# A change to a kernel

A Trainium2 kernel in raw Bass. Each change is traced through the code before it is run; then its result is given, and at the end why.

## The inputs

From the reference program:

~~~python
kernel_name = 'mk_xattn_ffn_d1_seqx_r4_c6ec25'
~~~

The reference program's inputs, by name, type and shape:

~~~text
x: float32 [16, 128, 256]
ctx_1024: float32 [16, 128, 256]
L0_xattn_wqg: float32 [256]
L0_xattn_bqg: float32 [256]
L0_xattn_wkg: float32 [256]
L0_xattn_bkg: float32 [256]
L0_xattn_wvg: float32 [256]
L0_xattn_bvg: float32 [256]
L0_xattn_wql: float32 [256]
L0_xattn_bql: float32 [256]
L0_xattn_wkl: float32 [256]
L0_xattn_bkl: float32 [256]
L0_xattn_wvl: float32 [256]
L0_xattn_bvl: float32 [256]
L0_xattn_wp: float32 [256]
L0_xattn_bp: float32 [256]
L0_ffn_gate_w: float32 [256, 8]
L0_ffn_w1: float32 [8, 256, 1024]
L0_ffn_b1: float32 [8, 1024]
L0_ffn_w2: float32 [8, 1024, 256]
L0_ffn_b2: float32 [8, 256]
~~~

## The kernel

This version passes the check below. Parts that the changes do not touch are left out, as marked.

~~~python
from contextlib import ExitStack
import concourse.bass as bass
from concourse import mybir
ALU = mybir.AluOpType
ACT = mybir.ActivationFunctionType
AX = mybir.AxisListType
F32 = mybir.dt.float32
I32 = mybir.dt.int32
BF16 = mybir.dt.bfloat16
F16 = mybir.dt.float16
P = 128
EPS = 1e-5
BIG = 3.0e38
def after(eng, sem, value):
    if not isinstance(value, int) or value > 0:
        eng.wait_ge(sem, value)
def run_steps(eng, first, last, steady_from, steady_to, step):
    for i in range(first, steady_from):
        step(i, i)
    pairs = (steady_to - steady_from) // 2
    with eng.Fori(0, pairs) as pair:
        for u in range(2):
            step(pair * 2 + (steady_from + u), steady_from + u)
    for i in range(steady_from + 2 * pairs, last):
        step(i, i)
def xattn_moe_kernel(nc, x, ctx_in, wqg, bqg, wkg, bkg, wvg, bvg, wql, bql, wkl, bkl, wvl, bvl, wp, bp,
                     gate_w, w1, b1, w2, b2, out):
    T, _, D = x.shape
    E, _, F = w1.shape
    C = D // P
    FC = F // P
    NH = 4
    HD = D // NH
    TOKENS = T * P
    NB = 2 * TOKENS // P + E - 1
    ROWS = TOKENS + P
    SCALE = float(D) ** -0.5
    GROUPS = 4
    TG = T // GROUPS
    xn_dram = nc.dram_tensor("xn_rows", (ROWS, D + E), F32, kind="Internal").ap()
    acc_dram = nc.dram_tensor("acc_rows", (ROWS, D), F32, kind="Internal").ap()
    out_rows = out.rearrange("b s d -> (b s) d")
    with ExitStack() as ctx:
        def sb(name, shape, dt=F32):
            return ctx.enter_context(nc.sbuf_tensor(name, shape, dt))
        def sem(name):
            return ctx.enter_context(nc.semaphore(name))
        W1 = sb("W1", [P, E, C, F])
        W2 = sb("W2", [P, E, FC, D])
        X = sb("X", [P, T, D])
        XW = X[:, :, :].rearrange("p t d -> p (t d)")\
            .rearrange("p (n c f) -> p n c f", n=2, c=C)
        CX = sb("CX", [P, 2, NH, 2, HD])
        def carver(whole):
            used = [0]
            def piece(*shape):
                n = 1
                for s in shape:
                    n *= s
                a = whole[:, used[0]:used[0] + n]
                used[0] += n
                names = "abcd"[:len(shape)]
                return a.rearrange(f"p ({' '.join(names)}) -> p {' '.join(names)}", **dict(zip(names, shape)))
            return piece
        shared = sb("shared", [P, 30 * D])
        att = carver(shared)
        rout = carver(shared)
        exs = carver(shared)
        QW = att(2, D)
        QB = att(2, D)
        KW = att(2, D)
        KB = att(2, D)
        BP = att(D)
        ident = sb("ident", [P, P])
        ones = sb("ones", [P, P], BF16)
        notri = sb("notri", [P, P], BF16)
        vrows = sb("vrows", [NH * 2 + C, P])
        vcols = sb("vcols", [P, NH * 2 + C])
        b2rows = sb("b2rows", [E, D])
# ... lines 80 to 82 left out
        b1T = sb("b1T", [P, E * FC])
        GW = sb("GW", [P, C, E])
        half = sb("half", [P, 1])
# ... lines 86 to 95 left out
        rsum = sb("rsum", [P, 2, 4])
        rinv = sb("rinv", [P, 2, 4])
        rw = sb("rw", [P, 2, 4])
        aT = att(C, P)
        vT = att(2, NH, P)
        xn = sb("xn", [P, 2, D])
        xnT = sb("xnT", [P, C, P])
# ... lines 103 to 138 left out
        V = rout(2 * T * NB // 2)[:, :].bitcast(F16).rearrange("p (t b) -> p t b", b=NB)
# ... lines 140 to 143 left out
        gix = sb("gix", [P, 2], I32)
        six = sb("six", [P, 2], I32)
        XG = exs(2, D + E)
        XT = exs(2, C, P)
        hb = exs(FC, P)
        hT = exs(2, FC, P)
        Y = exs(2, D)
        B2 = sb("B2", [3, E, D], BF16)
        ones3 = sb("ones3", [3, P], BF16)
        ps = [ctx.enter_context(nc.psum_tensor(f"bank{n}", [P, 512], F32)) for n in range(8)]
# ... lines 154 to 159 left out
        pMisc = ps[6][:, T * E:3 * T * E]
        pTok = ps[7][:, 0:NB]
        pHT = [[ps[2 * n + m][:, :].rearrange("p (c n) -> p c n", n=P) for m in range(2)] for n in range(2)]
        pY = [ps[4][:, 0:D], ps[5][:, 0:D]]
        pGT = ps[6][:, 0:D].rearrange("p (c n) -> p c n", c=C)
        x_in = [sem(f"x_in{g}") for g in range(GROUPS)]
        c_in = [sem(f"c_in{n}") for n in range(2)]
        kc_in, qc_in, bp_in, v_in, w_in = sem("kc_in"), sem("qc_in"), sem("bp_in"), sem("v_in"), sem("w_in")
# ... lines 168 to 174 left out
        made = sem("made")
        zeroed = sem("zeroed")
        kscaled = sem("kscaled")
        vtr, vcopied = sem("vtr"), sem("vcopied")
        st1a, st1, rsa, rs_ok = sem("st1a"), sem("st1"), sem("rsa"), sem("rs_ok")
        qmul, q_ok, kmul, k_ok, xb_ok = sem("qmul"), sem("q_ok"), sem("kmul"), sem("k_ok"), sem("xb_ok")
        s_ok, max_ok, exp_ok, inv_ok, rw_ok, pr_ok = (sem("s_ok"), sem("max_ok"), sem("exp_ok"), sem("inv_ok"),
                                                      sem("rw_ok"), sem("pr_ok"))
# ... lines 183 to 191 left out
        comb_mul, comb_ok, comb_out, v_ok = sem("comb_mul"), sem("comb_ok"), sem("comb_out"), sem("v_ok")
        gix_ok, six_ok = sem("gix_ok"), sem("six_ok")
        xg_ok = [sem(f"xg_ok{n}") for n in range(2)]
        got_w = sem("got_w")
        gt_ok, gts_ok, h_ok, hb_ok, gelu_ok, y_ok, ys_ok, added = (
            sem("gt_ok"), sem("gts_ok"), sem("h_ok"), sem("hb_ok"), sem("gelu_ok"), sem("y_ok"), sem("ys_ok"),
            sem("added"))
        MADE = 14
        RS_FIRST = -3
        A_FIRST, A_LAST = -4, T + 4
        A_FROM, A_TO = 4, T - 4
        B_LAST = NB + 2
        B_FROM, B_TO = 3, NB - 2
        B_TO -= (B_TO - B_FROM) % 2
        assert (A_TO - A_FROM) % 2 == 0
        def tile_on(i):
            return not isinstance(i, int) or 0 <= i < T
        def block_on(i):
            return not isinstance(i, int) or 0 <= i < NB
        def group_loaded(eng, sems, t):
            if isinstance(t, int):
                eng.wait_ge(sems[t // TG], 16)
            else:
                for s in sems:
                    eng.wait_ge(s, 16)
        block = ctx.enter_context(nc.Block())
        @block.sync
        def _(sp):
            def load_group(dst, src, g, s):
                sp.dma_start(dst[:, g * TG:(g + 1) * TG, :],
                             src[g * TG:(g + 1) * TG].rearrange("t p d -> p t d")).then_inc(s, 16)
            def load_ctx(t, n):
                for r in range(2):
                    sp.dma_start(CX[:, n, :, r, :], ctx_in[bass.ds(t, 1)].rearrange("a p (h e) -> p (a h) e", e=HD))\
                      .then_inc(c_in[n], 16)
            load_group(X, x, 0, x_in[0])
            load_ctx(0, 0)
            for dst, srcs in ((KW, (wkg, wkl)), (KB, (bkg, bkl))):
                for n, src in enumerate(srcs):
                    sp.dma_start(dst[:, n, :], src.partition_broadcast(P)).then_inc(kc_in, 16)
            load_ctx(1, 1)
            load_group(X, x, 1, x_in[1])
            sp.dma_start(BP[:, :], bp.partition_broadcast(P)).then_inc(bp_in, 16)
            for g in range(2, GROUPS):
                load_group(X, x, g, x_in[g])
            sp.wait_ge(zeroed, 1)
            sp.dma_start(xn_dram[TOKENS:ROWS, :], pr.rearrange("p n a d -> p (n a d)")[:, 0:D + E]).then_inc(zero_out, 16)
            sp.dma_start(acc_dram[TOKENS:ROWS, :], pr[:, 0].rearrange("p a d -> p (a d)")).then_inc(zero_out, 16)
            def tiles(i, u):
                t = i + 4
                if tile_on(t) and not (isinstance(t, int) and t < 2):
                    sp.wait_ge(k_ok, t - 1)
                    sp.wait_ge(ct_ok, t - 1)
                    load_ctx(t, u % 2)
                t = i - 1
                if tile_on(t):
                    sp.wait_ge(x1_ok, t + 1)
                    sp.dma_start(acc_dram[bass.ds(t * P, P), :], X[:, bass.ds(t, 1), :].rearrange("p a d -> p (a d)"))\
                      .then_inc(x1_out, 16)
                t, n = i - 2, u % 2
                if tile_on(t):
                    sp.wait_ge(xn_ok, t + 1)
                    sp.dma_start(xn_dram[bass.ds(t * P, P), 0:D], xn[:, n, :]).then_inc(xn_out[n], 16)
                j = i
                if tile_on(j):
                    sp.dma_start(W1[:, :, :, :].rearrange("p e c f -> p (e c) f")[:, bass.ds(j, 1), :]
                                 .rearrange("p a f -> p (a f)"),
                                 w1.rearrange("e (c p) f -> (e c) p f", p=P)[bass.ds(j, 1)]
                                 .rearrange("a p f -> p (a f)")).then_inc(w_in, 16)
                    sp.dma_start(W2[:, :, :, :].rearrange("p e (h c) d -> p (e h) c d", h=2)[:, bass.ds(j, 1)]
                                 .rearrange("p a c d -> p (a c) d"),
                                 w2.rearrange("e (h c p) d -> (e h) p c d", h=2, p=P)[bass.ds(j, 1)]
                                 .rearrange("a p c d -> p (a c) d")).then_inc(w_in, 16)
            run_steps(sp, -2, T + 2, A_FROM, A_TO, tiles)
            sp.wait_ge(comb_ok, 1)
            sp.dma_start(xn_dram[0:TOKENS, D:D + E].rearrange("(t p) e -> p t e", p=P), comb).then_inc(comb_out, 16)
            sp.wait_ge(expert_ok, 1)
            sp.wait_ge(x1_out, 16 * T)
            sp.wait_ge(w_in, 16 * 2 * T)
            def stage(b, n):
                if block_on(b):
                    e = sp.value_load(expert[0:1, bass.ds(b, 1)], min_val=0, max_val=E - 1)
                    after(sp, h_ok, 2 * (b - 1))
                    if isinstance(b, int) and b == 1:
                        sp.wait_ge(xg_ok[0], 16)
                    sp.dma_start(XW[:, n], W1[:, bass.ds(e, 1)].rearrange("p a c f -> p (a c) f"))\
                      .then_inc(w1s_in[n], 16)
            run_steps(sp, 0, NB, B_FROM, B_TO, lambda i, u: stage(i, u % 2))
            TH = TG // 2
            sp.wait_ge(added, 16 * NB)
            for g in range(2 * GROUPS):
                rows = slice(g * TH * P, (g + 1) * TH * P)
                sp.dma_start(X[:, g * TH:(g + 1) * TH, :], acc_dram[rows, :].rearrange("(t p) d -> p t d", p=P))\
                  .then_inc(acc_in[g], 16)
            sp.wait_ge(res_out, 16 * 2 * GROUPS)
        @block.gpsimd
        def _(pool):
# ... lines 289 to 291 left out
            pool.memset(pr, 0.0).then_inc(zeroed, 1)
            pool.memset(half[:, :], -0.5).then_inc(made, 1)
            pool.memset(eps[:, :], EPS).then_inc(made, 1)
            pool.memset(ident[:, :], 0.0).then_inc(made, 1)
            pool.memset(ones[:, :], 1.0).then_inc(made, 1)
            pool.wait_ge(made, 4)
            pool.affine_select(out=ident[:, :], in_=ident[:, :], compare_op=ALU.not_equal, fill=1.0, base=0,
                               pattern=[[-1, P]], channel_multiplier=1).then_inc(made, 1)
            pool.memset(notri[:, :], 0.0).then_inc(zeroed, 1)
            pool.wait_ge(zeroed, 2)
            pool.affine_select(out=notri[:, :], in_=notri[:, :], compare_op=ALU.is_ge, fill=-1.0, base=-1,
                               pattern=[[1, P]], channel_multiplier=-1).then_inc(made, 1)
            pool.iota(iotaB128[:, :], pattern=[[P, NB]], base=0, channel_multiplier=0,
                      allow_small_or_imprecise_dtypes=True).then_inc(made, 1)
            pool.iota(iotaE[:, :], pattern=[[1, E]], base=-E, channel_multiplier=0,
                      allow_small_or_imprecise_dtypes=True).then_inc(made, 1)
            pool.iota(iotaB[:, :], pattern=[[1, NB]], base=0, channel_multiplier=0,
                      allow_small_or_imprecise_dtypes=True).then_inc(made, 1)
            pool.iota(iotaR[:, :], pattern=[[1, P]], base=0, channel_multiplier=0,
                      allow_small_or_imprecise_dtypes=True).then_inc(made, 1)
            pool.iota(tokid[:, :], pattern=[[P, T]], base=-TOKENS, channel_multiplier=1,
                      allow_small_or_imprecise_dtypes=True).then_inc(made, 1)
            pool.iota(slotno[:, :], pattern=[[0, 1]], base=0, channel_multiplier=1,
                      allow_small_or_imprecise_dtypes=True).then_inc(made, 1)
            pool.memset(onesE[:, :], 1.0).then_inc(made, 1)
            pool.memset(ones3[:, :], 1.0).then_inc(made, 1)
            pool.memset(segm[:, :, :], 1.0).then_inc(zeroed, 1)
            pool.wait_ge(zeroed, 3)
            pool.memset(segm[:, :, 0:1], 0.0).then_inc(zeroed, 1)
            def attention(i, u):
# ... lines 322 to 338 left out
                if tile_on(t):
# ... lines 340 to 343 left out
                    pool.tensor_tensor(k[:, n].rearrange("p g (h e) -> p g h e", e=HD), c,
                                       KW.rearrange("p g (h e) -> p g h e", e=HD), ALU.mult).then_inc(kmul, 1)
                    pool.wait_ge(kmul, t + 1)
                    pool.tensor_tensor(k[:, n], k[:, n], KB[:, :, :], ALU.add).then_inc(k_ok, 1)
                t = i
                if tile_on(t):
                    xt = X[:, bass.ds(t, 1), :].rearrange("p a d -> p (a d)")
                    pool.wait_ge(q_ok, t + 1)
                    pool.wait_ge(bp_in, 16)
                    pool.tensor_tensor(xt, xt, BP[:, :], ALU.add).then_inc(xb_ok, 1)
            run_steps(pool, A_FIRST, A_LAST, A_FROM, A_TO, attention)
            def by_expert(a):
                return a.rearrange("p (t o) -> p t o", o=1).broadcast_to([P, T, E])
            pool.wait_ge(w_ok, 2)
            pool.tensor_tensor(comb, mk[0], by_expert(wk2[:, 0, :]), ALU.mult).then_inc(comb_mul, 1)
            pool.tensor_tensor(combB, mk[1], by_expert(wk2[:, 1, :]), ALU.mult).then_inc(comb_mul, 1)
            pool.wait_ge(comb_mul, 2)
            pool.tensor_tensor(comb, comb, combB, ALU.add).then_inc(comb_ok, 1)
            for n in range(2):
                pool.wait_ge(ohb_ok, 1)
# ... lines 364 to 369 left out
            pool.wait_ge(xn_out[0], 16 * (T // 2))
            def experts(i, u):
                b, n = i + 2, u % 2
                if block_on(b):
                    after(pool, xg_ok[n], 8 * (b - n))
                    pool.tensor_copy(gix[:, n:n + 1], row_of[:, bass.ds(b, 1)]).then_inc(gix_ok, 1)
                    pool.wait_ge(xn_out[1], 16 * (T // 2))
                    pool.wait_ge(gix_ok, b + 1)
                    after(pool, gt_ok, b - 1)
                    after(pool, got_w, b - 1)
                    pool.sem_inc(waited_pool, 1)
                    pool.indirect_dma_start(out=XG[:, n, :], out_offset=None, in_=xn_dram,
                                            in_offset=bass.IndirectOffsetOnAxis(ap=gix[:, n:n + 1], axis=0))\
                        .then_inc(xg_ok[n], 16)
                b, n = i - 2, u % 2
                if block_on(b):
                    after(pool, added, 16 * b)
                    pool.tensor_copy(six[:, n:n + 1], row_of[:, bass.ds(b, 1)]).then_inc(six_ok, 1)
                    pool.wait_ge(x1_out, 16 * T)
                    pool.wait_ge(six_ok, b + 1)
                    pool.wait_ge(ys_ok, b + 1)
                    pool.sem_inc(waited_pool, 1)
                    pool.indirect_dma_start(out=acc_dram,
                                            out_offset=bass.IndirectOffsetOnAxis(ap=six[:, n:n + 1], axis=0),
                                            in_=Y[:, n, :], in_offset=None, compute_op=ALU.add,
                                            bounds_check=ROWS - 1, oob_is_err=True).then_inc(added, 16)
            run_steps(pool, -2, B_LAST, B_FROM, B_TO, experts)
        @block.scalar
        def _(act):
            for r, (wv, bv) in enumerate(((wvg, bvg), (wvl, bvl))):
                for m, src in enumerate((wv, bv)):
                    act.dma_start(vrows[m * NH:(m + 1) * NH, r * HD:(r + 1) * HD], src.rearrange("(h e) -> h e", e=HD))\
                       .then_inc(v_in, 16)
            act.dma_start(vrows[2 * NH:2 * NH + C, :], wp.rearrange("(c p) -> c p", p=P)).then_inc(v_in, 16)
            act.dma_start(b1rows[:, :], b1.rearrange("e (c p) -> (e c) p", p=P)).then_inc(v_in, 16)
            act.dma_start(GW[:, :, :], gate_w.rearrange("(c p) e -> p c e", p=P)).then_inc(v_in, 16)
            act.dma_start(b2rows[:, :], b2).then_inc(b2_in, 16)
            act.wait_ge(vtr, 2)
            act.activation(vcols[:, :], pMisc[:, 0:2 * NH + C], ACT.Copy).then_inc(vcopied, 1)
            act.activation(b1T[:, :], pMisc[:, 64:64 + E * FC], ACT.Copy).then_inc(vcopied, 1)
            act.wait_ge(vcopied, 2)
            act.activation(vcols[:, 2 * NH:], vcols[:, 2 * NH:], ACT.Copy, scale=2.0).then_inc(vcopied, 1)
            def attention(i, u):
                t = i - 1
                if tile_on(t):
                    act.wait_ge(at_ok, t + 1)
                    after(act, o_ok, t)
                    act.activation(aT, pAT, ACT.Copy).then_inc(as_ok, 1)
                t, n = i, u % 2
                if tile_on(t):
                    act.wait_ge(max_ok, t + 1)
                    after(act, pr_ok, t - 1)
                    for a in range(4):
                        act.activation(ex[:, n, a, :], pS[n][:, a // 2, a % 2, :], ACT.Exp, bias=nmax[:, n, a:a + 1],
                                       accum_out=rsum[:, n, a:a + 1]).then_inc(exp_ok, 1)
                t = i - 3
                if tile_on(t):
                    act.wait_ge(xt_ok, t + 1)
                    after(act, l_ok, t)
                    act.activation(xnT[:, :, :], pXT, ACT.Copy).then_inc(xts_ok, 1)
                t, n = i + 1, (u + 1) % 2
                if tile_on(t):
                    act.wait_ge(ct_ok, t + 1)
                    after(act, o_ok, t - 1)
                    for h in range(NH):
                        act.activation(vT[:, n, h, :], pCT[n][:, h, :], ACT.Identity,
                                       bias=vcols[:, NH + h:NH + h + 1], scale=vcols[:, h:h + 1]).then_inc(vt_ok, 1)
            run_steps(act, A_FIRST, A_LAST, A_FROM, A_TO, attention)
            act.wait_ge(b2_cut, 5)
            for r in range(3):
                act.dma_start(B2[r:r + 1, :, :], b2part[:, r, :]).then_inc(b2_placed, 16)
            act.wait_ge(gap_ok, 1)
            act.activation(ew, sel, ACT.Exp).then_inc(gate_exp, 1)
            def experts(i, u):
                b, n = i, u % 2
                if block_on(b):
                    after(act, y_ok, b - 1)
                    for m in range(2):
                        act.wait_ge(hb_ok, 2 * b + (m + 1))
                        act.activation(hT[:, n, 4 * m:4 * m + 4, :], hb[:, 4 * m:4 * m + 4, :], ACT.Gelu)\
                           .then_inc(gelu_ok, 1)
            run_steps(act, 0, B_LAST, B_FROM, B_TO, experts)
            TH = TG // 2
            for g in range(2 * GROUPS):
                rows = slice(g * TH * P, (g + 1) * TH * P)
                act.wait_ge(acc_in[g], 16)
                act.dma_start(out_rows[rows, :].rearrange("(t p) d -> p t d", p=P), X[:, g * TH:(g + 1) * TH, :])\
                   .then_inc(res_out, 16)
        @block.vector
        def _(dve):
            dve.wait_ge(kc_in, 16 * 4)
            dve.tensor_scalar(KW[:, :, :], KW[:, :, :], SCALE, None, ALU.mult).then_inc(kscaled, 1)
            dve.tensor_scalar(KB[:, :, :], KB[:, :, :], SCALE, None, ALU.mult).then_inc(kscaled, 1)
            def attention(i, u):
                t, n = i, u % 2
                if tile_on(t):
# ... lines 466 to 505 left out
                if tile_on(t):
# ... lines 507 to 515 left out
                    dve.tensor_tensor(pr[:, n], ex[:, n],
                                      rw[:, n, :].rearrange("p (a b) -> p a b", b=1).broadcast_to([P, 4, HD]),
                                      ALU.mult).then_inc(pr_ok, 1)
                t, n = i - 1, u % 2
                if tile_on(t):
                    xt = X[:, bass.ds(t, 1), :].rearrange("p a d -> p (a d)")
                    dve.wait_ge(xb_ok, t + 1)
                    dve.wait_ge(o_ok, t + 1)
                    dve.tensor_tensor(xt, pO, xt, ALU.add).then_inc(x1_ok, 1)
                    dve.wait_ge(x1_ok, t + 1)
                    after(dve, st2, t)
# ... lines 527 to 530 left out
                    after(dve, rsa, t + (1 - RS_FIRST))
                    dve.sem_inc(waited_dve, 1)
                    dve.bn_aggr(mv[:, n, 1, :], st6[:, 1, :]).then_inc(st2, 1)
            run_steps(dve, A_FIRST, A_LAST, A_FROM, A_TO, attention)
            dve.wait_ge(b2_in, 16)
            cuts = [0]
            def cut(ins):
                ins.then_inc(b2_cut, 1)
                cuts[0] += 1
                dve.wait_ge(b2_cut, cuts[0])
# ... lines 541 to 546 left out
            def chain(ins):
                ins.then_inc(route, 1)
                steps[0] += 1
                dve.wait_ge(route, steps[0])
            def over_e(a):
                return a.rearrange("p (t o) -> p t o", o=1).broadcast_to([P, T, E])
# ... lines 553 to 601 left out
            for h in range(N2 // 4):
                dve.tensor_tensor(ohR[:, 4 * h:4 * h + 4, :],
                                  iotaR[:, :].rearrange("p (o s) -> p o s", o=1).broadcast_to([P, 4, P]),
                                  slots[:, 4 * h:4 * h + 4].broadcast_to([P, 4, P]), ALU.is_equal).then_inc(ohr_ok, 1)
                if h == 1:
                    chain(dve.tensor_tensor(cmpb, iotaB128[:, :].rearrange("p (b o) -> p b o", o=1)
# ... lines 608 to 610 left out
                    chain(dve.tensor_reduce(ebf[:, :], cmpb, AX.X, ALU.add))
                    dve.tensor_scalar(expert[:, :], ebf[:, :], float(E - 1), None, ALU.min).then_inc(expert_ok, 1)
            dve.wait_ge(table_mm, N2)
            chain(dve.tensor_scalar(tv[:, :], pTok, 0.0, slotno[:, 0:1], ALU.is_ge, ALU.mult))
            dve.scalar_tensor_tensor(out=row_of[:, :], in0=pTok, scalar=float(TOKENS), in1=tv[:, :],
                                     op0=ALU.add, op1=ALU.add).then_inc(tok_ok, 1)
            dve.wait_ge(tok_ok, 1)
            dve.wait_ge(expert_ok, 1)
            def experts(i, u):
                b, n = i + 1, (u + 1) % 2
                if block_on(b):
                    dve.wait_ge(gt_ok, b + 1)
                    after(dve, h_ok, 2 * (b - 1))
                    dve.tensor_copy(XT[:, n], pGT).then_inc(gts_ok, 1)
                b, n = i, u % 2
                if block_on(b):
                    e = dve.value_load(expert[0:1, bass.ds(b, 1)], min_val=0, max_val=E - 1)
                    after(dve, ys_ok, b - 1)
                    dve.wait_ge(xg_ok[n], 8 * (b + 2 - n))
                    dve.tensor_copy(w_of[:, n:n + 1], XG[:, n, bass.ds(e + D, 1)]).then_inc(got_w, 1)
                    for m in range(2):
                        dve.wait_ge(h_ok, 2 * b + (m + 1))
                        after(dve, gelu_ok, 2 * b + (m - 1) if not isinstance(b, int) else 2 * b + m - 1)
                        dve.tensor_tensor(hb[:, 4 * m:4 * m + 4, :], pHT[n][m],
                                          b1T[:, bass.ds(e * FC + 4 * m, 4)].rearrange("p (c o) -> p c o", o=1)
                                          .broadcast_to([P, 4, P]), ALU.add).then_inc(hb_ok, 1)
                b, n = i - 1, (u - 1) % 2
                if block_on(b):
                    dve.wait_ge(y_ok, b + 1)
                    after(dve, added, 16 * (b - 1))
                    dve.wait_ge(got_w, b + 1)
                    dve.tensor_scalar(Y[:, n, :], pY[n], w_of[:, n:n + 1], None, ALU.mult).then_inc(ys_ok, 1)
            run_steps(dve, -1, B_LAST, B_FROM, B_TO, experts)
        @block.tensor
        def _(pe):
            pe.wait_ge(made, MADE)
            pe.wait_ge(v_in, 16 * 7)
            pe.transpose(pMisc[:, 0:2 * NH + C], vrows[:, :], ident[0:2 * NH + C, 0:2 * NH + C]).then_inc(vtr, 1)
            pe.transpose(pMisc[:, 64:64 + E * FC], b1rows[:, :], ident[0:E * FC, 0:E * FC]).then_inc(vtr, 1)
            def attention(i, u):
                t, n = i + 1, (u + 1) % 2
                if tile_on(t):
# ... lines 653 to 655 left out
                    for c in range(C):
                        for g in range(2):
                            for h in range(2):
                                ch = slice(c * P + h * HD, c * P + (h + 1) * HD)
                                mm = pe.matmul(pS[n][h * HD:(h + 1) * HD, c, g, :], q[:, n, g, ch], k[:, n, g, ch],
                                               start=True, stop=True)
                    mm.then_inc(s_ok, 1)
                t, n = i + 2, u % 2
                if tile_on(t):
# ... lines 665 to 678 left out
                if tile_on(t):
# ... lines 680 to 682 left out
                    for h in range(NH):
                        mm = pe.matmul(pO[:, h * HD:(h + 1) * HD], vT[:, n, h, :],
                                       aT[:, h // 2, (h % 2) * HD:(h % 2 + 1) * HD], start=True, stop=True)
                    mm.then_inc(o_ok, 1)
                t = i - 4
                if tile_on(t):
                    pe.wait_ge(xts_ok, t + 1)
                    for c in range(C):
                        mm = pe.matmul(pL[:, bass.ds(t, 1), :].rearrange("p a e -> p (a e)"), xnT[:, c, :], GW[:, c, :],
                                       start=(c == 0), stop=(c == C - 1))
                    mm.then_inc(l_ok, 1)
                t, n = i, u % 2
                if tile_on(t):
                    pe.wait_ge(pr_ok, t + 1)
                    after(pe, as_ok, t)
                    for c in range(C):
                        mm = pe.transpose(pAT[:, c, :], pr[:, n, 2 * c:2 * c + 2, :].rearrange("p g e -> p (g e)"),
                                          ident[:, :])
                    mm.then_inc(at_ok, 1)
            run_steps(pe, A_FIRST, A_LAST, A_FROM, A_TO, attention)
            pe.wait_ge(mask_ok, 1)
            pe.matmul(pMisc[:, 0:T * E], notri[:, :], chosen[:, :], start=True, stop=True)
            pe.matmul(pMisc[:, T * E:2 * T * E], ones[:, :], chosen[:, :], start=True, stop=True).then_inc(rank_ok, 1)
            for t in range(2 * T):
                pe.wait_ge(ohr_ok, t // 4 + 1)
                pe.wait_ge(v_ok, t // T + 1)
                pe.matmul(pTok, ohR[:, t, :], V[:, t, :], start=(t == 0), stop=(t == 2 * T - 1)).then_inc(table_mm, 1)
            pe.wait_ge(w_in, 16 * 2 * T)
            pe.wait_ge(b2_placed, 16 * 3)
            pe.wait_ge(expert_ok, 1)
            def experts(i, u):
                b, n = i + 1, (u + 1) % 2
                if block_on(b):
                    pe.wait_ge(xg_ok[n], 8 * (b + 2 - n))
                    after(pe, gts_ok, b)
                    for c in range(C):
                        mm = pe.transpose(pGT[:, c, :], XG[:, n, c * P:(c + 1) * P], ident[:, :])
                    mm.then_inc(gt_ok, 1)
                b, n = i, u % 2
                if block_on(b):
                    pe.wait_ge(w1s_in[n], 8 * (b + 2 - n))
                    pe.wait_ge(gts_ok, b + 1)
                    after(pe, hb_ok, 2 * (b - 1))
                    for m in range(2):
                        for f in range(4 * m, 4 * m + 4):
                            for c in range(C):
                                mm = pe.matmul(pHT[n][m][:, f % 4, :], XW[:, n, c, f * P:(f + 1) * P], XT[:, n, c, :],
                                               start=(c == 0), stop=(c == C - 1))
                        mm.then_inc(h_ok, 1)
                b, n = i - 1, (u - 1) % 2
                if block_on(b):
                    e = pe.value_load(expert[0:1, bass.ds(b, 1)], min_val=0, max_val=E - 1)
                    pe.wait_ge(gelu_ok, 2 * (b + 1))
                    after(pe, ys_ok, b - 1)
                    for f in range(FC):
                        pe.matmul(pY[n], hT[:, n, f, :], W2[:, bass.ds(e, 1), f, :].rearrange("p a d -> p (a d)"),
                                  start=(f == 0), stop=False)
                    pe.matmul(pY[n], ones3[:, :], B2[:, bass.ds(e, 1), :].rearrange("p a d -> p (a d)"),
                              start=False, stop=True).then_inc(y_ok, 1)
            run_steps(pe, -1, B_LAST, B_FROM, B_TO, experts)
_INS = ["x", "ctx_1024", "L0_xattn_wqg", "L0_xattn_bqg", "L0_xattn_wkg", "L0_xattn_bkg", "L0_xattn_wvg", "L0_xattn_bvg",
        "L0_xattn_wql", "L0_xattn_bql", "L0_xattn_wkl", "L0_xattn_bkl", "L0_xattn_wvl", "L0_xattn_bvl", "L0_xattn_wp",
        "L0_xattn_bp", "L0_ffn_gate_w", "L0_ffn_w1", "L0_ffn_b1", "L0_ffn_w2", "L0_ffn_b2"]
def kernel(**inputs):
# ... lines 747 to 752 left out
    for name in _INS:
        a = _np.ascontiguousarray(inputs[name])
        arrays[f"in_{name}"] = a
        args.append(nc.dram_tensor(f"in_{name}", a.shape, _mybir.dt.from_np(a.dtype), kind="ExternalInput").ap())
    args.append(nc.dram_tensor("out_0", inputs["x"].shape, _mybir.dt.float32, kind="ExternalOutput").ap())
# ... lines 758 to 761 left out
~~~

## The check

Each version is built for the chip and then run in the instruction-level simulator with its race detector on. The run must end, and the outputs must be finite and agree with the reference within bounds. A version can fail by a data race, a semaphore race, a deadlock, NaN or inf, wrong values, a read of memory that it has not written, or a refusal by the build. The simulator fills memory that was never written with NaN and refuses most reads of bytes that still belong to an earlier tile.

## Change 1, to the kernel above

~~~diff
--- before.py
+++ after.py
@@ -14,14 +14,16 @@
 def after(eng, sem, value):
     if not isinstance(value, int) or value > 0:
         eng.wait_ge(sem, value)
-def run_steps(eng, first, last, steady_from, steady_to, step):
-    for i in range(first, steady_from):
-        step(i, i)
-    pairs = (steady_to - steady_from) // 2
-    with eng.Fori(0, pairs) as pair:
-        for u in range(2):
-            step(pair * 2 + (steady_from + u), steady_from + u)
-    for i in range(steady_from + 2 * pairs, last):
+def run_steps(eng, first, last, steady, step):
+    i = first
+    for begin, end in steady:
+        for i in range(i, begin):
+            step(i, i)
+        with eng.Fori(0, (end - begin) // 2) as pair:
+            for u in (begin, begin + 1):
+                step(pair * 2 + u, u)
+        i = end
+    for i in range(i, last):
         step(i, i)
 def xattn_moe_kernel(nc, x, ctx_in, wqg, bqg, wkg, bkg, wvg, bvg, wql, bql, wkl, bkl, wvl, bvl, wp, bp,
                      gate_w, w1, b1, w2, b2, out):
@@ -35,6 +37,8 @@
     NB = 2 * TOKENS // P + E - 1
     ROWS = TOKENS + P
     SCALE = float(D) ** -0.5
+    XSCALE = 256.0
+    WSCALE = 2.0 ** 14
     GROUPS = 4
     TG = T // GROUPS
     xn_dram = nc.dram_tensor("xn_rows", (ROWS, D + E), F32, kind="Internal").ap()
@@ -45,11 +49,18 @@
             return ctx.enter_context(nc.sbuf_tensor(name, shape, dt))
         def sem(name):
             return ctx.enter_context(nc.semaphore(name))
-        W1 = sb("W1", [P, E, C, F])
+        W1 = sb("W1", [P, E, C, 2, F], F16)
         W2 = sb("W2", [P, E, FC, D])
+        W1in = W2[:, :, :, :].rearrange("p e c d -> p e (c d)")\
+            .rearrange("p e (c f) -> p e c f", f=F)
+        w1sq = sb("w1sq", [P, E, C])
+        w1sum = sb("w1sum", [P, E])
+        w1pow2 = sb("w1pow2", [P, E])
+        w1scale = sb("w1scale", [P, E])
+        h_unscale = sb("h_unscale", [P, E])
         X = sb("X", [P, T, D])
-        XW = X[:, :, :].rearrange("p t d -> p (t d)")\
-            .rearrange("p (n c f) -> p n c f", n=2, c=C)
+        XW = X[:, :, :].rearrange("p t d -> p (t d)").bitcast(F16)\
+            .rearrange("p (n c r f) -> p n c r f", n=2, c=C, r=2)
         CX = sb("CX", [P, 2, NH, 2, HD])
         def carver(whole):
             used = [0]
@@ -73,6 +84,7 @@
         BP = att(D)
         ident = sb("ident", [P, P])
         ones = sb("ones", [P, P], BF16)
+        ones32 = sb("ones32", [P, P])
         notri = sb("notri", [P, P], BF16)
         vrows = sb("vrows", [NH * 2 + C, P])
         vcols = sb("vcols", [P, NH * 2 + C])
@@ -96,6 +108,7 @@
         rsum = sb("rsum", [P, 2, 4])
         rinv = sb("rinv", [P, 2, 4])
         rw = sb("rw", [P, 2, 4])
+        squares = att(F // 2)[:, :].bitcast(BF16)
         aT = att(C, P)
         vT = att(2, NH, P)
         xn = sb("xn", [P, 2, D])
@@ -144,7 +157,7 @@
         gix = sb("gix", [P, 2], I32)
         six = sb("six", [P, 2], I32)
         XG = exs(2, D + E)
-        XT = exs(2, C, P)
+        XT = exs(2 * C * P)[:, :].bitcast(F16).rearrange("p (n r c t) -> p n r c t", n=2, r=2, c=C)
         hb = exs(FC, P)
         hT = exs(2, FC, P)
         Y = exs(2, D)
@@ -176,6 +189,10 @@
         zeroed = sem("zeroed")
         kscaled = sem("kscaled")
         vtr, vcopied = sem("vtr"), sem("vcopied")
+        w1_in = [sem(f"w1_in{e}") for e in range(E)]
+        sq_ok, sqsum_ok, wsum_ok, wpow_ok, scale_step, scale_ok = (
+            sem("sq_ok"), sem("sqsum_ok"), sem("wsum_ok"), sem("wpow_ok"), sem("scale_step"), sem("scale_ok"))
+        high_ok, low_ok = sem("high_ok"), sem("low_ok")
         st1a, st1, rsa, rs_ok = sem("st1a"), sem("st1"), sem("rsa"), sem("rs_ok")
         qmul, q_ok, kmul, k_ok, xb_ok = sem("qmul"), sem("q_ok"), sem("kmul"), sem("k_ok"), sem("xb_ok")
         s_ok, max_ok, exp_ok, inv_ok, rw_ok, pr_ok = (sem("s_ok"), sem("max_ok"), sem("exp_ok"), sem("inv_ok"),
@@ -192,20 +209,27 @@
         comb_mul, comb_ok, comb_out, v_ok = sem("comb_mul"), sem("comb_ok"), sem("comb_out"), sem("v_ok")
         gix_ok, six_ok = sem("gix_ok"), sem("six_ok")
         xg_ok = [sem(f"xg_ok{n}") for n in range(2)]
-        got_w = sem("got_w")
+        got_w, xh_ok = sem("got_w"), sem("xh_ok")
         gt_ok, gts_ok, h_ok, hb_ok, gelu_ok, y_ok, ys_ok, added = (
             sem("gt_ok"), sem("gts_ok"), sem("h_ok"), sem("hb_ok"), sem("gelu_ok"), sem("y_ok"), sem("ys_ok"),
             sem("added"))
-        MADE = 14
+        MADE = 15
         RS_FIRST = -3
         A_FIRST, A_LAST = -4, T + 4
-        A_FROM, A_TO = 4, T - 4
+        STEADY = ((4, E), (E, T - 4))
         B_LAST = NB + 2
         B_FROM, B_TO = 3, NB - 2
         B_TO -= (B_TO - B_FROM) % 2
-        assert (A_TO - A_FROM) % 2 == 0
+        B_STEADY = ((B_FROM, B_TO),)
         def tile_on(i):
             return not isinstance(i, int) or 0 <= i < T
+        def squares_on(u):
+            return 0 <= u < E
+        def cut_on(u):
+            return E <= u < 2 * E
+        def w1_loaded(eng, e):
+            for s in ([w1_in[e]] if isinstance(e, int) else w1_in):
+                eng.wait_ge(s, 16)
         def block_on(i):
             return not isinstance(i, int) or 0 <= i < NB
         def group_loaded(eng, sems, t):
@@ -252,31 +276,29 @@
                 if tile_on(t):
                     sp.wait_ge(xn_ok, t + 1)
                     sp.dma_start(xn_dram[bass.ds(t * P, P), 0:D], xn[:, n, :]).then_inc(xn_out[n], 16)
-                j = i
-                if tile_on(j):
-                    sp.dma_start(W1[:, :, :, :].rearrange("p e c f -> p (e c) f")[:, bass.ds(j, 1), :]
-                                 .rearrange("p a f -> p (a f)"),
-                                 w1.rearrange("e (c p) f -> (e c) p f", p=P)[bass.ds(j, 1)]
-                                 .rearrange("a p f -> p (a f)")).then_inc(w_in, 16)
-                    sp.dma_start(W2[:, :, :, :].rearrange("p e (h c) d -> p (e h) c d", h=2)[:, bass.ds(j, 1)]
-                                 .rearrange("p a c d -> p (a c) d"),
-                                 w2.rearrange("e (h c p) d -> (e h) p c d", h=2, p=P)[bass.ds(j, 1)]
-                                 .rearrange("a p c d -> p (a c) d")).then_inc(w_in, 16)
-            run_steps(sp, -2, T + 2, A_FROM, A_TO, tiles)
+                e = i + 4
+                if isinstance(e, int) and 0 <= e < E:
+                    sp.dma_start(W1in[:, e], w1[e].rearrange("(c p) f -> p c f", p=P)).then_inc(w1_in[e], 16)
+                e = i - 12
+                if isinstance(e, int) and 0 <= e < E:
+                    sp.wait_ge(low_ok, C * (e + 1))
+                    sp.dma_start(W2[:, e], w2[e].rearrange("(c p) d -> p c d", p=P)).then_inc(w_in, 16)
+            run_steps(sp, -4, E, STEADY[:1], tiles)
+            run_steps(sp, E, T + 4, STEADY[1:], tiles)
             sp.wait_ge(comb_ok, 1)
             sp.dma_start(xn_dram[0:TOKENS, D:D + E].rearrange("(t p) e -> p t e", p=P), comb).then_inc(comb_out, 16)
             sp.wait_ge(expert_ok, 1)
             sp.wait_ge(x1_out, 16 * T)
-            sp.wait_ge(w_in, 16 * 2 * T)
+            sp.wait_ge(low_ok, C * E)
             def stage(b, n):
                 if block_on(b):
                     e = sp.value_load(expert[0:1, bass.ds(b, 1)], min_val=0, max_val=E - 1)
                     after(sp, h_ok, 2 * (b - 1))
                     if isinstance(b, int) and b == 1:
                         sp.wait_ge(xg_ok[0], 16)
-                    sp.dma_start(XW[:, n], W1[:, bass.ds(e, 1)].rearrange("p a c f -> p (a c) f"))\
+                    sp.dma_start(XW[:, n], W1[:, bass.ds(e, 1)].rearrange("p a c r f -> p (a c) r f"))\
                       .then_inc(w1s_in[n], 16)
-            run_steps(sp, 0, NB, B_FROM, B_TO, lambda i, u: stage(i, u % 2))
+            run_steps(sp, 0, NB, B_STEADY, lambda i, u: stage(i, u % 2))
             TH = TG // 2
             sp.wait_ge(added, 16 * NB)
             for g in range(2 * GROUPS):
@@ -294,7 +316,8 @@
             pool.memset(eps[:, :], EPS).then_inc(made, 1)
             pool.memset(ident[:, :], 0.0).then_inc(made, 1)
             pool.memset(ones[:, :], 1.0).then_inc(made, 1)
-            pool.wait_ge(made, 4)
+            pool.memset(ones32[:, :], 1.0).then_inc(made, 1)
+            pool.wait_ge(made, 5)
             pool.affine_select(out=ident[:, :], in_=ident[:, :], compare_op=ALU.not_equal, fill=1.0, base=0,
                                pattern=[[-1, P]], channel_multiplier=1).then_inc(made, 1)
             pool.memset(notri[:, :], 0.0).then_inc(zeroed, 1)
@@ -351,7 +374,10 @@
                     pool.wait_ge(q_ok, t + 1)
                     pool.wait_ge(bp_in, 16)
                     pool.tensor_tensor(xt, xt, BP[:, :], ALU.add).then_inc(xb_ok, 1)
-            run_steps(pool, A_FIRST, A_LAST, A_FROM, A_TO, attention)
+            run_steps(pool, A_FIRST, E, STEADY[:1], attention)
+            pool.wait_ge(wsum_ok, 1)
+            pool.tensor_tensor(w1pow2[:, :], w1sum[:, :], half[:, :].broadcast_to([P, E]), ALU.pow).then_inc(wpow_ok, 1)
+            run_steps(pool, E, A_LAST, STEADY[1:], attention)
             def by_expert(a):
                 return a.rearrange("p (t o) -> p t o", o=1).broadcast_to([P, T, E])
             pool.wait_ge(w_ok, 2)
@@ -393,7 +419,7 @@
                                             out_offset=bass.IndirectOffsetOnAxis(ap=six[:, n:n + 1], axis=0),
                                             in_=Y[:, n, :], in_offset=None, compute_op=ALU.add,
                                             bounds_check=ROWS - 1, oob_is_err=True).then_inc(added, 16)
-            run_steps(pool, -2, B_LAST, B_FROM, B_TO, experts)
+            run_steps(pool, -2, B_LAST, B_STEADY, experts)
         @block.scalar
         def _(act):
             for r, (wv, bv) in enumerate(((wvg, bvg), (wvl, bvl))):
@@ -422,6 +448,19 @@
                     for a in range(4):
                         act.activation(ex[:, n, a, :], pS[n][:, a // 2, a % 2, :], ACT.Exp, bias=nmax[:, n, a:a + 1],
                                        accum_out=rsum[:, n, a:a + 1]).then_inc(exp_ok, 1)
+                if squares_on(u):
+                    w1_loaded(act, i)
+                    for c in range(C):
+                        after(act, sq_ok, C * i + c)
+                        act.activation(squares, W1in[:, bass.ds(i, 1), c, :].rearrange("p a f -> p (a f)"), ACT.Square,
+                                       accum_out=w1sq[:, bass.ds(i, 1), c]).then_inc(sq_ok, 1)
+                if cut_on(u):
+                    e = i - E
+                    act.wait_ge(scale_ok, 2)
+                    for c in range(C):
+                        act.activation(W1[:, bass.ds(e, 1), c, 0, :].rearrange("p a f -> p (a f)"),
+                                       W1in[:, bass.ds(e, 1), c, :].rearrange("p a f -> p (a f)"), ACT.Copy,
+                                       scale=w1scale[:, bass.ds(e, 1)]).then_inc(high_ok, 1)
                 t = i - 3
                 if tile_on(t):
                     act.wait_ge(xt_ok, t + 1)
@@ -434,13 +473,19 @@
                     for h in range(NH):
                         act.activation(vT[:, n, h, :], pCT[n][:, h, :], ACT.Identity,
                                        bias=vcols[:, NH + h:NH + h + 1], scale=vcols[:, h:h + 1]).then_inc(vt_ok, 1)
-            run_steps(act, A_FIRST, A_LAST, A_FROM, A_TO, attention)
+            run_steps(act, A_FIRST, E, STEADY[:1], attention)
+            run_steps(act, E, A_LAST, STEADY[1:], attention)
             act.wait_ge(b2_cut, 5)
             for r in range(3):
                 act.dma_start(B2[r:r + 1, :, :], b2part[:, r, :]).then_inc(b2_placed, 16)
             act.wait_ge(gap_ok, 1)
             act.activation(ew, sel, ACT.Exp).then_inc(gate_exp, 1)
             def experts(i, u):
+                b, n = i + 1, (u + 1) % 2
+                if block_on(b):
+                    act.wait_ge(gt_ok, b + 1)
+                    after(act, h_ok, 2 * (b - 1))
+                    act.activation(XT[:, n, 0], pGT, ACT.Copy, scale=XSCALE).then_inc(xh_ok, 1)
                 b, n = i, u % 2
                 if block_on(b):
                     after(act, y_ok, b - 1)
@@ -448,7 +493,7 @@
                         act.wait_ge(hb_ok, 2 * b + (m + 1))
                         act.activation(hT[:, n, 4 * m:4 * m + 4, :], hb[:, 4 * m:4 * m + 4, :], ACT.Gelu)\
                            .then_inc(gelu_ok, 1)
-            run_steps(act, 0, B_LAST, B_FROM, B_TO, experts)
+            run_steps(act, -1, B_LAST, B_STEADY, experts)
             TH = TG // 2
             for g in range(2 * GROUPS):
                 rows = slice(g * TH * P, (g + 1) * TH * P)
@@ -531,7 +576,27 @@
                     after(dve, rsa, t + (1 - RS_FIRST))
                     dve.sem_inc(waited_dve, 1)
                     dve.bn_aggr(mv[:, n, 1, :], st6[:, 1, :]).then_inc(st2, 1)
-            run_steps(dve, A_FIRST, A_LAST, A_FROM, A_TO, attention)
+                if cut_on(u):
+                    e = i - E
+                    for c in range(C):
+                        dve.wait_ge(high_ok, C * e + (c + 1))
+                        dve.scalar_tensor_tensor(out=W1[:, bass.ds(e, 1), c, 1, :].rearrange("p a f -> p (a f)"),
+                                                 in0=W1in[:, bass.ds(e, 1), c, :].rearrange("p a f -> p (a f)"),
+                                                 scalar=w1scale[:, bass.ds(e, 1)],
+                                                 in1=W1[:, bass.ds(e, 1), c, 0, :].rearrange("p a f -> p (a f)"),
+                                                 op0=ALU.mult, op1=ALU.subtract).then_inc(low_ok, 1)
+            run_steps(dve, A_FIRST, E, STEADY[:1], attention)
+            dve.wait_ge(sqsum_ok, 1)
+            dve.tensor_scalar(w1sum[:, :], pMisc[:, 0:E], 1e-30, None, ALU.max).then_inc(wsum_ok, 1)
+            dve.wait_ge(wpow_ok, 1)
+            power, undone = w1pow2[:, :].bitcast(I32), h_unscale[:, :].bitcast(I32)
+            dve.tensor_scalar(power, power, 0x7F800000, None, ALU.bitwise_and).then_inc(scale_step, 1)
+            dve.wait_ge(scale_step, 1)
+            dve.tensor_scalar(undone, power, -1.0, float(0x7F000000), ALU.mult, ALU.add).then_inc(scale_step, 1)
+            dve.tensor_scalar(w1scale[:, :], w1pow2[:, :], WSCALE, None, ALU.mult).then_inc(scale_ok, 1)
+            dve.wait_ge(scale_step, 2)
+            dve.tensor_scalar(h_unscale[:, :], h_unscale[:, :], 1.0 / (WSCALE * XSCALE), None, ALU.mult)               .then_inc(scale_ok, 1)
+            run_steps(dve, E, A_LAST, STEADY[1:], attention)
             dve.wait_ge(b2_in, 16)
             cuts = [0]
             def cut(ins):
@@ -619,9 +684,10 @@
             def experts(i, u):
                 b, n = i + 1, (u + 1) % 2
                 if block_on(b):
-                    dve.wait_ge(gt_ok, b + 1)
+                    dve.wait_ge(xh_ok, b + 1)
                     after(dve, h_ok, 2 * (b - 1))
-                    dve.tensor_copy(XT[:, n], pGT).then_inc(gts_ok, 1)
+                    dve.scalar_tensor_tensor(out=XT[:, n, 1], in0=pGT, scalar=XSCALE, in1=XT[:, n, 0],
+                                             op0=ALU.mult, op1=ALU.subtract).then_inc(gts_ok, 1)
                 b, n = i, u % 2
                 if block_on(b):
                     e = dve.value_load(expert[0:1, bass.ds(b, 1)], min_val=0, max_val=E - 1)
@@ -631,16 +697,18 @@
                     for m in range(2):
                         dve.wait_ge(h_ok, 2 * b + (m + 1))
                         after(dve, gelu_ok, 2 * b + (m - 1) if not isinstance(b, int) else 2 * b + m - 1)
-                        dve.tensor_tensor(hb[:, 4 * m:4 * m + 4, :], pHT[n][m],
-                                          b1T[:, bass.ds(e * FC + 4 * m, 4)].rearrange("p (c o) -> p c o", o=1)
-                                          .broadcast_to([P, 4, P]), ALU.add).then_inc(hb_ok, 1)
+                        dve.scalar_tensor_tensor(out=hb[:, 4 * m:4 * m + 4, :], in0=pHT[n][m],
+                                                 scalar=h_unscale[:, bass.ds(e, 1)],
+                                                 in1=b1T[:, bass.ds(e * FC + 4 * m, 4)]
+                                                 .rearrange("p (c o) -> p c o", o=1).broadcast_to([P, 4, P]),
+                                                 op0=ALU.mult, op1=ALU.add).then_inc(hb_ok, 1)
                 b, n = i - 1, (u - 1) % 2
                 if block_on(b):
                     dve.wait_ge(y_ok, b + 1)
                     after(dve, added, 16 * (b - 1))
                     dve.wait_ge(got_w, b + 1)
                     dve.tensor_scalar(Y[:, n, :], pY[n], w_of[:, n:n + 1], None, ALU.mult).then_inc(ys_ok, 1)
-            run_steps(dve, -1, B_LAST, B_FROM, B_TO, experts)
+            run_steps(dve, -1, B_LAST, B_STEADY, experts)
         @block.tensor
         def _(pe):
             pe.wait_ge(made, MADE)
@@ -699,7 +767,12 @@
                         mm = pe.transpose(pAT[:, c, :], pr[:, n, 2 * c:2 * c + 2, :].rearrange("p g e -> p (g e)"),
                                           ident[:, :])
                     mm.then_inc(at_ok, 1)
-            run_steps(pe, A_FIRST, A_LAST, A_FROM, A_TO, attention)
+            run_steps(pe, A_FIRST, E, STEADY[:1], attention)
+            pe.wait_ge(sq_ok, C * E)
+            for c in range(C):
+                mm = pe.matmul(pMisc[:, 0:E], ones32[:, :], w1sq[:, :, c], start=(c == 0), stop=(c == C - 1))
+            mm.then_inc(sqsum_ok, 1)
+            run_steps(pe, E, A_LAST, STEADY[1:], attention)
             pe.wait_ge(mask_ok, 1)
             pe.matmul(pMisc[:, 0:T * E], notri[:, :], chosen[:, :], start=True, stop=True)
             pe.matmul(pMisc[:, T * E:2 * T * E], ones[:, :], chosen[:, :], start=True, stop=True).then_inc(rank_ok, 1)
@@ -707,7 +780,7 @@
                 pe.wait_ge(ohr_ok, t // 4 + 1)
                 pe.wait_ge(v_ok, t // T + 1)
                 pe.matmul(pTok, ohR[:, t, :], V[:, t, :], start=(t == 0), stop=(t == 2 * T - 1)).then_inc(table_mm, 1)
-            pe.wait_ge(w_in, 16 * 2 * T)
+            pe.wait_ge(w_in, 16 * E)
             pe.wait_ge(b2_placed, 16 * 3)
             pe.wait_ge(expert_ok, 1)
             def experts(i, u):
@@ -726,8 +799,10 @@
                     for m in range(2):
                         for f in range(4 * m, 4 * m + 4):
                             for c in range(C):
-                                mm = pe.matmul(pHT[n][m][:, f % 4, :], XW[:, n, c, f * P:(f + 1) * P], XT[:, n, c, :],
-                                               start=(c == 0), stop=(c == C - 1))
+                                for w, x in ((0, 0), (0, 1), (1, 0)):
+                                    mm = pe.matmul(pHT[n][m][:, f % 4, :], XW[:, n, c, w, f * P:(f + 1) * P],
+                                                   XT[:, n, x, c, :], start=(c == 0 and w == 0 and x == 0),
+                                                   stop=(c == C - 1 and w == 1))
                         mm.then_inc(h_ok, 1)
                 b, n = i - 1, (u - 1) % 2
                 if block_on(b):
@@ -739,7 +814,7 @@
                                   start=(f == 0), stop=False)
                     pe.matmul(pY[n], ones3[:, :], B2[:, bass.ds(e, 1), :].rearrange("p a d -> p (a d)"),
                               start=False, stop=True).then_inc(y_ok, 1)
-            run_steps(pe, -1, B_LAST, B_FROM, B_TO, experts)
+            run_steps(pe, -1, B_LAST, B_STEADY, experts)
 _INS = ["x", "ctx_1024", "L0_xattn_wqg", "L0_xattn_bqg", "L0_xattn_wkg", "L0_xattn_bkg", "L0_xattn_wvg", "L0_xattn_bvg",
         "L0_xattn_wql", "L0_xattn_bql", "L0_xattn_wkl", "L0_xattn_bkl", "L0_xattn_wvl", "L0_xattn_bvl", "L0_xattn_wp",
         "L0_xattn_bp", "L0_ffn_gate_w", "L0_ffn_w1", "L0_ffn_b1", "L0_ffn_w2", "L0_ffn_b2"]
~~~

### Trace

1. The diff in order.
- `run_steps` takes a list of steady ranges.
- `XSCALE` and `WSCALE` are added. `W1` becomes F16 with a high/low axis, `W1in` is a view of `W2`, and five small scale tiles appear. `XW` is bitcast to F16.
- `ones32`, `squares` (att carve) and an F16 `XT` are added. New semaphores: `w1_in`, `sq_ok`, `sqsum_ok`, `wsum_ok`, `wpow_ok`, `scale_step`, `scale_ok`, `high_ok`, `low_ok`, `xh_ok`. `MADE` becomes 15.
- `STEADY`, `B_STEADY`, `squares_on`, `cut_on` and `w1_loaded` are added.
- SP loads w1 into `W1in` and later w2 into `W2`; staging waits on `low_ok`.
- Pool gets the memset and a pow. ACT gets squares, the high cut and the high half of `XT`. DVE gets the low cut, the scales, the low half of `XT` and unscaling. PE gets a sum in `pMisc` and three-product matmuls.

2. Shapes. The old w1 load runs j over T on E*C rows. `hb` uses eight chunks, so F=1024. `h * HD` for two heads per chunk gives C=2, D=256, HD=64. The constants fit T=16, E=8, NB=39. `W1` holds 8*2*2*1024*2 = 65536 bytes, as before. `W1in` views 8*256 = 2048 words per expert as 2*1024. `XW` has 8192 halves = 2*2*2*1024. `XT` has 1024 halves = 2*2*2*128. The exs pieces total 4624 words of 7680. The `squares` carve adds 512 words; visible att pieces are 16*D of 30*D, with the rest left out (lines 86 to 95), so that total cannot be formed. Tile growth outside it is under 1 KiB.

3. Loop indices. `STEADY` is ((4,8),(8,12)). The first call runs -4..3 statically and 4..7 in the Fori; the second has an empty prefix, 8..11 in the Fori, then 12..19. Squares cover i=0..7 and cuts cover i=8..15, so e=0..7. On SP, w1 loads occur at i=-4..3 and w2 loads at i=12..19, all with integer e. At i=-4 and -3 the context load has t=0 and 1 and is skipped by `t < 2`. Every tile and expert is covered once. `B_STEADY` is (3,37), 17 pairs, with the same parity as before.

4. Is `W1in` complete before it is read? ACT waits `w1_in[i]` at 16, or all eight in the Fori. At ACT i=4 it needs w1[7], issued at SP i=3 after `k_ok` 6, `ct_ok` 6, `x1_ok` 3 and `xn_ok` 2. Those are tiles no later than 5, whose printed producers run at iteration 3 or earlier; no cycle shows in the printed waits.

5. Is the w2 load safe over `W1in`? ACT raises `high_ok`, DVE waits `high_ok >= C*e+c+1` and then raises `low_ok`, and SP waits `low_ok >= 2*(e+1)` before `W2[:, e]`. ACT's and DVE's reads are both behind that count. Expert 7 waits for 16. PE later waits `w_in >= 128`, which is exactly eight DMAs. The Trainium skill page on DMA says only the full count means landed, and the full count is what is awaited.

6. Scale arithmetic. `w1sq` is written for all 16 (e,c) pairs, and the accumulator sums one row per instruction. PE waits `sq_ok >= 16` and ones32 sums over partitions. DVE clamps, Pool raises to -0.5 with `half`, and DVE masks the exponent. `power * -1 + 0x7F000000` works on multiples of 2^23 no larger than 255*2^23, so fp32 is exact and gives the inverse power. The masked read waits `wpow_ok`; the `undone` and `w1scale` ops wait `scale_step` 1; the last waits 2. `scale_ok` reaches 2 only after both. The total factor 2^22 matches `h_unscale`.

7. Range. The power is at most 1/norm, so |w|*scale stays at or below 2^14, below the fp16 limit. Normalised x times 256 is small enough for ordinary layer-norm values. The dropped low*low product is about 2^-22 relative. No overflow or loss of precision follows.

8. `made`: half, eps, ident, ones and ones32 are five, and the wait is 5. One more increment turns 14 into 15. Closed.

9. Is `XT` reuse protected? For block b, ACT waits `gt_ok` b+1 and `h_ok` 2*(b-1). The latter means PE has read slot b-2, and PE got there through `gts_ok` b-1, so DVE's read of the high half is also behind it. DVE waits `xh_ok` b+1, which implies `gt_ok`; PE waits `gts_ok` b+1. `pGT` in bank 6 is read by ACT, then DVE, and rewritten by PE only after `gts_ok`. There is no bank overlap.

10. Does the new ACT step close a cycle? ACT i needs `gt_ok` i+2 (PE iteration i, first block) and `h_ok` 2i (PE i-1). DVE i needs `xh_ok` i+2 from that ACT step. PE's matmul of block i needs `gts_ok` i+1 from DVE i-1, and its y step needs `gelu_ok` 2i from ACT i-1. Each dependency points earlier.

11. Does the mid-loop barrier hang? PE waits `sq_ok` 16 after i=7; ACT reaches it after the exps of tile 7, whose `s_ok` came from PE i=6. DVE then waits `sqsum_ok`, Pool `wsum_ok`, DVE `wpow_ok`, and ACT `scale_ok` at i=8. The chain is acyclic on printed lines.

12. Can `pMisc` collide? DVE reads `pMisc[:, 0:E]` in bank 6 while PE goes on to i=8. `pMisc` starting at column T*E suggests that `pL` fills columns 0..127 of the same bank. PE's `pL` write of tile 4 waits only `xts_ok` 5, which ACT can reach at i=7. Earlier work in PE's i=8 is two transpose groups, eight score matmuls and the o matmuls, the last after ACT's copy of tile 7; gates on q lie in left-out lines 653 to 655. The bank of `pL` is in left-out lines 154 to 159. The question stays open. The open-group part closes: each `pL` pair is contiguous on PE, so the new start clears no open sum.

13. Operands: both inputs of the new F16 matmuls are F16, PSUM is read by ACT and DVE only, and Pool's pow uses SBUF. Dynamic offsets in free dimensions only.

14. Weighing: the handoffs of `W1in`, `XT` and the scales close with exact counts. The riskiest new access is DVE's read of `pMisc[:, 0:E]`, ordered after its writer by `dve.wait_ge(sqsum_ok, 1)` but not visibly ordered before the next bank 6 write. A bank conflict is the chief alternative. The printed lines lean narrowly to a pass.

Verdict before the run: it passes the check (chance of passing: 57 in 100).

### Result

The version failed with a data race.

~~~text
PsumBankConflict: PSUM bank conflict (core 0): PE WRITE(bank6) and the earlier DVE READ(bank6) both use PSUM bank 6, partitions 0-31, and nothing orders them: the earlier instruction is DVE instruction #106 and engine PE is only synchronized with DVE instructions through #103.
Prior Instruction I-1888 : DVE TensorScalarPtr wait:S[sqsum_ok]>=1 out=[dt.float32@w1sum_set:[[8, 128], [1, 8]]] in=[dt.float32@bank6_set+128:[[512, 128], [1, 8]], 0.000000000000000000000000000001] op0=AluOpType.max reverse0=False op1=AluOpType.bypass reverse1=False apply_transpose=False is_tensor_scalar_addr=False is_scalar_tensor_tensor=False is_tensor_tensor_scan=False negate_second_output=False  update:S[wsum_ok]++1
Current Instruction I-3110 :  PE Matmult out=[dt.float32@bank6_set:R[PE_tmp_3108][[512, 128], [1, 8]]] in=[dt.float32@GW_set:[[16, 128], [1, 8]], dt.float32@xnT_set:[[256, 128], [1, 128]]] start_tensor_calc=True stop_tensor_calc=False tile_size=(128, 128) tile_position=(0, 0) 
~~~

## Trying a fix

Step 12 left exactly this open: the prior DVE read is the clamp of `pMisc[:, 0:E]` (`bank6_set+128`), raising `wsum_ok`; the current PE matmul is the `pL` write through `GW` and `xnT` in bank 6. PE needs a wait for `wsum_ok` before its second range.

~~~diff
--- before.py
+++ after.py
@@ -773,4 +773,5 @@
                 mm = pe.matmul(pMisc[:, 0:E], ones32[:, :], w1sq[:, :, c], start=(c == 0), stop=(c == C - 1))
             mm.then_inc(sqsum_ok, 1)
+            pe.wait_ge(wsum_ok, 1)
             run_steps(pe, E, A_LAST, STEADY[1:], attention)
             pe.wait_ge(mask_ok, 1)
~~~

`wsum_ok` rises when the DVE clamp completes, so every later PE write to bank 6 follows that read. The count stays 1 and no space is added. The new risk is a deadlock: PE iteration 8 now waits for DVE through iteration 7. Printed producers for those steps are in PE iterations no later than 7, though gates in left-out lines are unseen. A further race hidden behind this one remains possible. Chance of passing: 85 in 100.

The patched version passed the check.

The run confirms that `pe.wait_ge(wsum_ok, 1)` cures the race without deadlock; the patched version was not run on a chip. PE gives up overlapping its iteration 8 work in other banks with the clamp. The forecast's "Printed producers for those steps are in PE iterations no later than 7" is too strong: the tile index behind `o_ok` stands in left-out lines 665 to 678. The whole change is kept.

## Why change 1 failed

By the Trainium skill's page on PSUM, two engines may not be in one bank × 32-partition quadrant at once, disjoint columns included. The change adds a VectorE read of `pMisc` between the two halves of attention, where the printed code had none, and no wait of PE carries that read to the `pL` write. The chip does not stall: it raises `PSUM_COLLISION`, and reads can return wrong data. A chip would be harmed whenever the two overlap in time (not run).

The trace in hindsight. The trace's verdict was wrong. Step 12 reached the right pair and the right count, `xts_ok` 5 from ACT's i=7, then left the question open, and step 14 still leaned to a pass.

Step 12 turned to the work ahead of the `pL` write and to gates on q in left-out lines instead of asking which wait carries the DVE read. The printed code of the failing version answers much of that: `wsum_ok` has one waiter, on Pool; `scale_ok` has one waiter, on ACT at i=8, after the copy that frees PE; and PE's `pr_ok` wait stands after the `pL` block. That the left-out gates do not carry the read either is shown by the message alone, which has PE synchronized with DVE only through #103, short of the clamp at #106.

The bank of `pL` is not printed, but step 12 inferred it soundly: `pMisc = ps[6][:, T * E:3 * T * E]` leaves exactly T*E columns below it, the size of `pL` over all tiles.

Step 11 looked for a cycle in the chain; it did not ask whether PE waits for its end. Step 12's closing of the accumulation-group question was correct but bears on a different rule.

To carry over. When a change adds a VectorE read of a PSUM bank that PE keeps writing in the same 32-partition quadrants, even at other columns, find the semaphore raised by that read, or by a later VectorE instruction that completes after it, and the wait through which PE sees it before its next write there. A count from a third engine carries it only if that engine waited, directly or through others, on the read before raising the count.
